# A change to a kernel

A Trainium2 kernel in raw Bass. Each change is traced through the code before it is run; then its result is given, and at the end why.

## The inputs

From the reference program:

~~~python
kernel_name = 'mk_vit_tower_d1_tok_img512_r4_fe20cc'
~~~

The reference program's inputs, by name, type and shape:

~~~text
x: float32 [8, 32, 32, 29]
L0_tok_W: float32 [29, 128]
L0_attn_Wq: float32 [128, 128]
L0_attn_bq: float32 [128]
L0_attn_Wk: float32 [128, 128]
L0_attn_bk: float32 [128]
L0_attn_Wv: float32 [128, 128]
L0_attn_bv: float32 [128]
L0_attn_Wo: float32 [128, 128]
L0_attn_bo: float32 [128]
L0_ffn_ln_scale: float32 [128]
L0_ffn_ln_bias: float32 [128]
L0_ffn_shared_in_w: float32 [512, 128]
L0_ffn_shared_out_w: float32 [128, 256]
L0_ffn_shared_out_b: float32 [128]
L0_ffn_expert_in_w: float32 [512, 128]
L0_ffn_expert_out_weight: float32 [8, 128, 256]
L0_ffn_expert_out_bias: float32 [8, 128]
L0_ffn_group_gate_w: float32 [2, 128]
L0_ffn_expert_gate_w: float32 [8, 128]
L0_ffn_group_bias: float32 [2]
L0_ffn_expert_bias: float32 [8]
~~~

## The kernel

This version passes the check below. Parts that the changes do not touch are left out, as marked.

~~~python
from contextlib import ExitStack
import numpy as np
import concourse.bass as bass
from concourse import mybir
F32 = mybir.dt.float32
F32R = mybir.dt.float32r
ALU = mybir.AluOpType
ACT = mybir.ActivationFunctionType
AX = mybir.AxisListType
P = 128
B, S, F = 8, 1024, 29
TILES = S // P
HALF = 512
HT = HALF // P
HEADS, DH = 8, 16
G4 = 4
HID = 256
EXPERTS, GROUPS, EG = 8, 2, 4
NGATE = GROUPS + EXPERTS
GATE_W = 32
ODD = 64
STACK = ODD + 3 * DH
SHIFT = P - 2
EPS = 1e-5
MASK = -100000.0
VW = 32
UNITS = [(0, 0), (1, 0), (0, 1), (1, 1)]
SCORE_STEPS = [(u, HT * half + t, j) for u, (g, half) in enumerate(UNITS) for t in range(HT) for j in range(G4)]
PROB_STEPS = [(u, kt) for u, (g, half) in enumerate(UNITS) for kt in range(HT * (half + 1))]
NS, NP_, NU = len(SCORE_STEPS), len(PROB_STEPS), len(UNITS)
UNIT_S = NS // NU
DIAG = [k for k, (u, kt) in enumerate(PROB_STEPS) if kt >= HT * UNITS[u][1]]
UNIT_LAST = [max(k for k, (u, _) in enumerate(PROB_STEPS) if u == v) for v in range(NU)]
KEYS_USED = max(k for k, (_, kt) in enumerate(PROB_STEPS) if kt < HT)
PT_SLOTS = 2
def prob_columns(k):
    u, kt = PROB_STEPS[k]
    q0 = max(0, kt * P - UNITS[u][1] * HALF)
    return q0, min(q0, HALF - 256)
def later(i):
    return not (isinstance(i, int) and i == 0)
IN_STEPS = [(kind, c, half) for half in range(2) for kind in (1, 0) for c in range(HID // P)]
NIN = len(IN_STEPS)
FRONT_STEPS = [("emb", 0), ("turn1", 0), ("q", 0), ("k", 0), ("v", 0), ("emb", 1), ("turn1", 1), ("q", 1), ("k", 1),
               ("v", 1)]
NF = len(FRONT_STEPS)
LN_STEPS = 2
COMBINE = 3
ROUTE = 20
def of_next_image(st):
    return (st[0] in ("emb", "turn1", "q", "k", "v") or st[0] == "score" and st[1] < 2 * UNIT_S or
            st[0] == "turn" and st[1] < 2)
# ... lines 53 to 63 left out
    for half in range(2):
# ... lines 65 to 71 left out
WEAVE = (
# ... lines 73 to 76 left out
def period(weave, woven):
    left = {name: iter(stream) for name, stream in woven.items()}
    return [next(left[name]) for name in weave]
PERIOD = period(WEAVE, streams())
FIRST = sorted((st for st in PERIOD if of_next_image(st)),
               key=lambda st: (3 if st[0] == "turn" or st[0] == "score" and st[1] >= 6 else
                               2 if st in (("q", 1), ("k", 1), ("v", 1)) else 1 if st[0] == "score" else 0))
LAST_WEAVE = (
# ... lines 85 to 88 left out
LAST = period(LAST_WEAVE, {name: [st for st in stream if not of_next_image(st)] for name, stream in streams().items()})
def build(nc, x_t, tok_w, pos, wq, wk, wv, wo, bq, bk, bv, bo, ln_s, ln_b, w_in, w_shared, w_expert, w_bias,
          w_gate, b_gate, out):
    with ExitStack() as ctx:
        def sb(name, shape, dt=F32):
            return ctx.enter_context(nc.sbuf_tensor(name, shape, dt))
        def sem(name):
            return ctx.enter_context(nc.semaphore(name))
        bank = [ctx.enter_context(nc.psum_tensor(f"bank{n}", [P, HALF], F32)) for n in (4, 5, 6, 7)]
        pair = [ctx.enter_context(nc.psum_tensor(f"pair{n}", [P, 2 * HALF], F32)) for n in range(2)]
# ... lines 99 to 125 left out
        zt_h, zt_l = sb("zt_h", [P, S], F32R), sb("zt_l", [P, S], F32R)
        qk_h, qk_l = sb("qk_h", [P, 2, S], F32R), sb("qk_l", [P, 2, S], F32R)
        v = sb("v", [P, TILES, HEADS, VW])
        q_stack = sb("q_stack", [P, 2, HEADS, HALF], F32R)
        k_stack = sb("k_stack", [P, HEADS // 2, S], F32R)
        mx = sb("mx", [P, NS])
        mrow_h, mrow_l = sb("mrow_h", [UNIT_S, NU, P], F32R), sb("mrow_l", [UNIT_S, NU, P], F32R)
        pt = sb("pt", [P, PT_SLOTS, G4, HALF])
        wex_sb = pt[:, 0, :, :].rearrange("p (c x) q -> p c (x q)", c=HID // P)
        win_sb = pt[:, 1, 0:2, :].rearrange("p x q -> p (x q)")
# ... lines 136 to 177 left out
        x_in = sem("x_in")
        front_mm = sem("front_mm")
        h_made = sem("h_made")
        zt_made, qk_made = sem("zt_made"), sem("qk_made")
# ... lines 182 to 187 left out
        zth_made, ztl_made = sem("zth_made"), sem("ztl_made")
        qkh_made, qkl_made = sem("qkh_made"), sem("qkl_made")
        v_made = sem("v_made")
        stack_in = [sem(f"stack_in_{half}") for half in range(2)]
        s_ready, s_taken = sem("scores_ready"), sem("scores_taken")
        m_turned, mh_made, ml_made = sem("max_turned"), sem("mh_made"), sem("ml_made")
        m_in = [sem(f"max_in_stack_{u}") for u in range(NU)]
        st_ready, exp_done, mask_done = sem("st_ready"), sem("exp_done"), sem("mask_done")
        pv_done, pv_taken = sem("pv_done"), sem("pv_taken")
        to_ready, rec_made, an_made = sem("to_ready"), sem("rec_made"), sem("an_made")
# ... lines 198 to 200 left out
        z2t_ready, z2t_made = sem("z2t_ready"), sem("z2t_made")
        z2h_made, z2l_made = sem("z2h_made"), sem("z2l_made")
        gl_ready, route_step, eexp_done = sem("gl_ready"), sem("route_step"), sem("eexp_done")
        in_ready, tanh_done, gate_made, hid_made = sem("in_ready"), sem("tanh_done"), sem("gate_made"), sem("hid_made")
        hidh_made, hidl_made = sem("hidh_made"), sem("hidl_made")
        cnt_ready, cnt_taken = sem("cnt_ready"), sem("cnt_taken")
        shared_ready, base_made = sem("shared_ready"), sem("base_made")
        ex_ready, sela_made, sel_made, weighted, ex_step = (
            sem(n) for n in ("ex_ready", "sela_made", "sel_made", "weighted", "ex_step"))
        out_done = [sem(f"out_done_{half}") for half in range(2)]
        zeroed, ident_made = sem("zeroed"), sem("ident_made")
        stacks_zeroed = sem("stacks_zeroed")
        out_v = out.rearrange("b (t p) c -> b p t c", p=P)
        CONSTS = 6
        def halfs(half):
            return slice(half * HALF, (half + 1) * HALF)
        def tiles(half):
            return slice(half * HT, (half + 1) * HT)
        def front_step(i, what, half):
            return i * NF + FRONT_STEPS.index((what, half)) + 1
        def slot_summed(i, q):
            return (i * TILES + q // 4 * HT - 1 + q % 4) * COMBINE
        def words(ap):
            return ap.bitcast(F32)
        block = ctx.enter_context(nc.Block())
        @block.sync
        def _(sp):
            def load_x(i):
                sp.dma_start(x_sb[:], x_t[:, bass.ds(i * S, S)]).then_inc(x_in, 16)
            load_x(0)
            for dst, src in ((tokw_sb, tok_w), (pos_sb, pos)):
                sp.dma_start(dst[:], src).then_inc(w_in0, 16)
            for dst, src in ((wq_sb, wq), (wk_sb, wk), (bq_sb, bq), (bk_sb, bk),
                             (wv_sb, wv), (bv_sb, bv), (bo_sb, bo)):
                sp.dma_start(dst[:], src).then_inc(w_in1, 16)
            for dst, src in ((wo_sb, wo), (lns_sb, ln_s), (lnb_sb, ln_b), (win_sb, w_in), (wshared_sb, w_shared),
                             (wex_sb, w_expert), (wbias_sb, w_bias), (wgate_sb, w_gate), (bgate_sb, b_gate)):
                sp.dma_start(dst if dst is win_sb or dst is wex_sb else dst[:], src).then_inc(w_in2, 16)
            sp.wait_ge(const_made, CONSTS)
            sp.wait_ge(stacks_zeroed, 3)
            for n in range(HEADS // 2):
                sp.dma_start(words(k_stack[SHIFT:P, n, :]), words(minus1.rearrange("r c n -> r (c n)"))).then_inc(ones_in, 16)
            def stacks(i, half, w):
                if w == 0:
                    sp.wait_ge(qkh_made, i * 4 + 2 * half + 2)
                    sp.wait_ge(qkl_made, i * 4 + 2 * half + 2)
                for n, part in enumerate((qk_h, (qk_h, qk_l)[w], (qk_l, qk_h)[w])):
                    for odd in range(2):
                        to = slice(odd * ODD + n * DH, odd * ODD + (n + 1) * DH)
                        stack = k_stack[to, :, halfs(half)] if w else q_stack[to, half, odd::2, :]
                        rows = part[odd * (P // 2):(odd + 1) * (P // 2), w, halfs(half)]
                        sp.dma_start(words(stack), words(rows)).then_inc(stack_in[half], 16)
            def maxima(i, u):
                g, half = UNITS[u]
                sp.wait_ge(ml_made, i * NU + u + 1)
                for row, part in ((SHIFT, mrow_h), (SHIFT + 1, mrow_l)):
                    dst = q_stack[row:row + 1, half, g * G4:(g + 1) * G4, :]
                    sp.dma_start(words(dst), words(part[:, u, :])).then_inc(m_in[u], 16)
            def store(i, half):
                sp.wait_ge(ex_step, (i * TILES + (half + 1) * HT) * COMBINE)
                sp.dma_start(out_v[i, :, tiles(half), :], acc[:, tiles(half), :]).then_inc(out_done[half], 16)
            def stage(i, st, loads=True):
                if st[0] == "turn":
                    maxima(i, st[1])
                elif st == ("k", 0):
                    stacks(i, 0, 0)
                    if not later(i):
                        stacks(i, 0, 1)
                elif st == ("k", 1):
                    stacks(i, 1, 0)
                    stacks(i, 1, 1)
                    if loads:
                        load_x(i + 1)
                elif st == ("combine", 3):
                    store(i, 0)
                elif st == ("combine", 7):
                    store(i, 1)
            def keys(i):
                sp.wait_ge(exp_done, i * NP_ * G4 + (KEYS_USED + 1) * G4)
                stacks(i + 1, 0, 1)
            def image(i, loads):
                for n, st in enumerate(PERIOD):
                    stage(i + of_next_image(st), st, loads)
                    if n == max(PERIOD.index(("k", 0)), PERIOD.index(("prob", KEYS_USED, G4 - 1))):
                        keys(i)
            for st in FIRST:
                stage(0, st)
            image(0, True)
            for i in range(1, B - 2):
                image(i, True)
            image(B - 2, False)
            for st in LAST:
                stage(B - 1, st)
            for half in range(2):
                sp.wait_ge(out_done[half], B * 16)
        @block.tensor
        def _(pe):
            def split_mm(dst, wh, wl, xh, xl, first=True, last=True):
                nc.tensor.matmul(dst, wh, xh, start=first, stop=False)
                nc.tensor.matmul(dst, wl, xh, start=False, stop=False)
                return nc.tensor.matmul(dst, wh, xl, start=False, stop=last)
            def front(i, kind, half):
                if kind == "emb":
                    pe.wait_ge(x_in, (i + 1) * 16)
                    if later(i) and half == 0:
                        pe.wait_ge(ml_made, i * NU)
                    if later(i) and half == 1:
                        pe.wait_ge(ant_made, i * 2)
                    for t in range(HT):
                        mm = nc.tensor.matmul((b7, b6)[half][:, t * P:(t + 1) * P],
                                              x_sb[:, (half * HT + t) * P:(half * HT + t + 1) * P],
                                              tokw_sb[:], start=True, stop=True)
                    mm.then_inc(front_mm, 1)
                if kind == "turn1":
                    pe.wait_ge(z_made, i * TILES + (half + 1) * HT)
                    if later(i) and half == 1:
                        pe.wait_ge(z2h_made, i * 2)
                    for t in range(HT):
                        mm = nc.tensor.transpose((b7, b6)[half][:, t * P:(t + 1) * P], z[:, half * HT + t, :], ident[:])
                    mm.then_inc(front_mm, 1)
                if kind in ("q", "k"):
                    w = "qk".index(kind)
                    pe.wait_ge(ztl_made, i * 2 + half + 1)
                    pe.wait_ge(zth_made, i * 2 + half + 1)
                    if w == 0 and half and later(i):
                        pe.wait_ge(route_step, (i * 2 - 1) * ROUTE + 1)
                    elif w == 0 and half:
                        pe.wait_ge(v_made, i * 2 + 1)
                    if w and half == 0:
                        pe.wait_ge(qkh_made, i * 4 + 1)
                    split_mm((b6 if half and w else b7)[:], wqk_h[:, w, :], wqk_l[:, w, :], zt_h[:, halfs(half)],
                             zt_l[:, halfs(half)]).then_inc(front_mm, 1)
                if kind == "v":
                    if half:
                        pe.wait_ge(qkh_made, i * 4 + 3)
                    elif later(i):
                        pe.wait_ge(base_made, i * 2 - 1)
                    else:
                        pe.wait_ge(qkh_made, i * 4 + 2)
                    for t in range(HT):
                        mm = nc.tensor.matmul(b7[:, t * P:(t + 1) * P],
                                              zt[:, (half * HT + t) * P:(half * HT + t + 1) * P],
                                              wv_sb[:], start=True, stop=True)
                    mm.then_inc(front_mm, 1)
            def score(i, s):
                u, t, j = SCORE_STEPS[s]
                hd = UNITS[u][0] * G4 + j
                if s == 0:
                    pe.wait_ge(stack_in[0], i * 192 + 192)
                    if later(i):
                        pe.wait_ge(exp_done, i * NP_ * G4)
                if s == UNIT_S:
                    pe.wait_ge(ml_made, i * NU + 1)
                if s == 2 * UNIT_S:
                    pe.wait_ge(stack_in[1], i * 192 + 192)
                    if later(i):
                        pe.wait_ge(sel_made, i * TILES)
                if s >= 2:
                    pe.wait_ge(s_taken, i * NS + s - 1)
                n = (t + 1) * P
                dst = pair[s % 2] if t >= HT else (b4, b5)[s % 2]
                for a, b in ([(0, max(256, n))] if n <= HALF else [(0, HALF), (HALF, max(HALF + 256, n))]):
                    mm = nc.tensor.matmul(dst[:, a:b], q_stack[0:STACK, t // HT, hd, t % HT * P:(t % HT + 1) * P],
                                          k_stack[0:STACK, hd // 2, a:b], start=True, stop=True)
                mm.then_inc(s_ready, 1)
            def turn(i, u):
                if u == 2 and later(i):
                    pe.wait_ge(cnt_taken, i * 2)
                if u == 2:
                    pe.wait_ge(v_made, i * 2 + 2)
                if u == 3:
                    pe.wait_ge(ml_made, i * NU + 3)
                pe.wait_ge(s_taken, i * NS + (u + 1) * UNIT_S)
                nc.tensor.transpose((b4 if u < 2 else b7)[0:UNIT_S, 0:P], mx[:, u * UNIT_S:(u + 1) * UNIT_S],
                                    ident[:]).then_inc(m_turned, 1)
            def prob(i, k, j):
                u, kt = PROB_STEPS[k]
                g, half = UNITS[u]
# ... lines 379 to 381 left out
                if k == 0 and j == 0:
                    pe.wait_ge(ml_made, i * NU + 2)
                p = k * G4 + j
                if p >= 2:
                    pe.wait_ge(exp_done, i * NP_ * G4 + p - 1)
                hd = g * G4 + j
                nc.tensor.matmul((b4, b5)[p % 2][:, c0:HALF], k_stack[:, hd // 2, kt * P:(kt + 1) * P],
                                 q_stack[:, half, hd, c0:HALF], start=True, stop=True).then_inc(st_ready, 1)
            def weigh(i, k):
                u, kt = PROB_STEPS[k]
                g, half = UNITS[u]
                q0, _ = prob_columns(k)
                pe.wait_ge(exp_done, i * NP_ * G4 + (k + 1) * G4)
                if k in DIAG:
                    pe.wait_ge(mask_done, i * len(DIAG) + DIAG.index(k) + 1)
                if kt == 0 and u == 0:
                    pe.wait_ge(v_made, i * 2 + 2)
                    pe.wait_ge(qkh_made, i * 4 + 4)
                    if later(i):
                        pe.wait_ge(base_made, i * 2)
                if kt == 0 and u > 0:
                    pe.wait_ge(pv_taken, i * NU + u)
                for j in range(G4):
                    mm = nc.tensor.matmul(b6[32 * j:32 * j + VW, q0:HALF], v[:, kt, g * G4 + j, :],
                                          pt[:, k % PT_SLOTS, j, q0:HALF], start=(kt == 0),
                                          stop=(kt == HT * (half + 1) - 1), tile_position=(0, 32 * j))
                mm.then_inc(pv_done, 1)
            def post(i, st, more):
                kind, half = st[0], st[1]
                if kind == "to":
                    pe.wait_ge(pv_taken, i * NU + 2 * half + 2)
                    if half == 0:
                        pe.wait_ge(s_taken, (i + 1) * NS)
                    elif more:
                        pe.wait_ge(v_made, (i + 1) * 2 + 1)
                    else:
                        pe.wait_ge(base_made, i * 2 + 1)
                    for n in range(2):
                        for m in range(2):
                            t = half * HT + 2 * n + m
                            for g in range(2):
                                to = m * 256 + g * P
                                dst = (b6, b7)[n][:, to:to + P] if half else pair[0][:, n * HALF + to:n * HALF + to + P]
                                mm = nc.tensor.transpose(dst, ot[:, g, t * P:(t + 1) * P], ident[:])
                        mm.then_inc(to_ready, 1)
                if kind == "ant":
                    pe.wait_ge(an_made, i * HT + 2 * half + 2)
                    for t in range(HT):
                        mm = nc.tensor.transpose((b6 if half else pair[1])[:, t * P:(t + 1) * P],
                                                 an[:, half * HT + t, :], ident[:])
                    mm.then_inc(ant_ready, 1)
                if kind == "oproj":
                    pe.wait_ge(ant_made, i * 2 + half + 1)
                    for t in range(HT):
                        tt = half * HT + t
                        dst = b7[:, t * P:(t + 1) * P] if half else pair[1][:, HALF + t * P:HALF + (t + 1) * P]
                        mm = nc.tensor.matmul(dst, ant[:, tt * P:(tt + 1) * P], wo_sb[:], start=True, stop=True)
                    mm.then_inc(o_ready, 1)
                if kind == "z2t":
                    pe.wait_ge(z2_made, i * TILES + (half + 1) * HT)
                    if half and more:
                        pe.wait_ge(h_made, (i + 1) * 2 + 2)
                    for t in range(HT):
                        mm = nc.tensor.transpose((b6 if half else pair[0])[:, t * P:(t + 1) * P],
                                                 z2[:, half * HT + t, :], ident[:])
                    mm.then_inc(z2t_ready, 1)
                if kind == "gates":
                    pe.wait_ge(z2t_made, i * 2 + half + 1)
                    for t in range(HT):
                        tt = half * HT + t
                        to = (0 if half else HALF) + t * GATE_W
                        mm = nc.tensor.matmul((b7 if half else pair[0])[:, to:to + GATE_W],
                                              z2t[:, tt * P:(tt + 1) * P], wgate_sb[:], start=True, stop=True)
                    mm.then_inc(gl_ready, 1)
            def forward(i, st, more):
# ... lines 457 to 478 left out
                elif kind == "counts":
                    half = st[1]
                    pe.wait_ge(route_step, (i * 2 + half + 1) * ROUTE)
                    if half == 0 and more:
                        pe.wait_ge(qkh_made, (i + 1) * 4 + 2)
                    elif half == 0:
                        pe.wait_ge(ml_made, (i + 1) * NU)
# ... lines 486 to 490 left out
                elif kind == "shared":
# ... lines 492 to 494 left out
                    if half and more:
                        pe.wait_ge(qkh_made, (i + 1) * 4 + 4)
                    elif half:
                        pe.wait_ge(z2h_made, i * 2 + 2)
# ... lines 499 to 526 left out
            def stage(i, st, more=True):
                if st[0] == "score":
                    score(i, st[1])
                elif st[0] == "turn":
                    turn(i, st[1])
                elif st[0] == "prob":
                    prob(i, st[1], st[2])
                elif st[0] == "weigh":
                    weigh(i, st[1])
                elif of_next_image(st):
                    front(i, st[0], st[1])
                elif st[0] in ("in", "counts", "shared", "expert"):
                    forward(i, st, more)
                elif st[0] != "combine":
                    post(i, st, more)
            def image(i):
                for st in PERIOD:
                    stage(i + of_next_image(st), st)
# ... lines 545 to 561 left out
        def _(dve):
            def front(i, kind, half):
                if kind == "emb":
                    dve.wait_ge(front_mm, front_step(i, "emb", half))
                    nc.vector.tensor_tensor(h[:, tiles(half), :], (b7, b6)[half][:].rearrange("p (t c) -> p t c", c=P),
                                            pos_sb[:, tiles(half), :], ALU.add).then_inc(h_made, 1)
                    dve.wait_ge(h_made, i * 2 + half + 1)
                    for t in range(half * HT, (half + 1) * HT):
                        nc.vector.bn_stats(stats[:, t, :], h[:, t, :]).then_inc(stat1, 1)
                    dve.wait_ge(stat1, i * TILES + (half + 1) * HT)
                    for t in range(half * HT, (half + 1) * HT):
                        nc.vector.bn_aggr(mv[:, t, :], stats[:, t, :]).then_inc(mv_made, 1)
                if kind == "turn1":
                    dve.wait_ge(rs_made, i * 2 + half + 1)
                    for t in range(half * HT, (half + 1) * HT):
                        nc.vector.tensor_scalar(z[:, t, :], h[:, t, :], mv[:, t, 0:1], rs1[:, t:t + 1],
                                                ALU.subtract, ALU.mult).then_inc(z_made, 1)
                if kind == "v":
                    dve.wait_ge(front_mm, front_step(i, "v", half))
                    bias = bv_sb[:].rearrange("p (h d) -> p h d", d=DH).unsqueeze(1)
                    nc.vector.tensor_tensor(v[:, tiles(half), :, 0:DH],
                                            b7[:].rearrange("p (t h d) -> p t h d", h=HEADS, d=DH),
                                            bias.to_broadcast([P, HT, HEADS, DH]), ALU.add).then_inc(v_made, 1)
            def maxima_split(i, u):
                dve.wait_ge(m_turned, i * NU + u + 1)
                src = (b4 if u < 2 else b7)[0:UNIT_S, 0:P]
                nc.vector.tensor_copy(mrow_h[:, u, :], src).then_inc(mh_made, 1)
                dve.wait_ge(mh_made, i * NU + u + 1)
                nc.vector.tensor_tensor(mrow_l[:, u, :], src, mrow_h[:, u, :].bitcast(F32),
                                        ALU.subtract).then_inc(ml_made, 1)
            def score(i, s):
                u, t, j = SCORE_STEPS[s]
                n = (t + 1) * P
                col = u * UNIT_S + j * HT + t % HT
                dve.wait_ge(s_ready, i * NS + s + 1)
                src = (pair[s % 2] if t >= HT else (b4, b5)[s % 2])[:, 0:n]
                nc.vector.tensor_tensor_reduce(src, src, causal[:, S - n:S], 1.0, -3.0e38, ALU.add, ALU.max,
                                               mx[:, col:col + 1]).then_inc(s_taken, 1)
            def post(i, st):
                kind, half = st[0], st[1]
                if kind == "to":
                    for m in range(2):
                        n = 2 * half + m
                        dve.wait_ge(to_ready, i * HT + n + 1)
                        src = ((b6, b7)[m][:] if half else pair[0][:, m * HALF:(m + 1) * HALF]).rearrange(
                            "p (k w) -> p k w", w=VW)
                        rc = rec[:, 2 * n:2 * n + 2, :].rearrange("p t h -> p (t h)")
                        nc.vector.reciprocal(rc, src[:, :, DH]).then_inc(rec_made, 1)
                        dve.wait_ge(rec_made, i * HT + n + 1)
                        nc.vector.tensor_tensor(an[:, 2 * n:2 * n + 2, :].rearrange("p t (h d) -> p (t h) d", d=DH),
                                                src[:, :, 0:DH], rc.unsqueeze(2).to_broadcast([P, 2 * HEADS, DH]),
                                                ALU.mult).then_inc(an_made, 1)
                if kind == "oproj":
                    dve.wait_ge(hb_made, i * 2 + half + 1)
                    if later(i):
                        dve.wait_ge(out_done[half], i * 16)
                    src = b7[:] if half else pair[1][:, HALF:2 * HALF]
                    dve.wait_ge(o_ready, i * 2 + half + 1)
                    nc.vector.tensor_tensor(h2[:, tiles(half), :], src.rearrange("p (t c) -> p t c", c=P),
                                            h[:, tiles(half), :], ALU.add).then_inc(h2_made, 1)
                    dve.wait_ge(h2_made, i * 2 + half + 1)
                    for t in range(half * HT, (half + 1) * HT):
                        nc.vector.bn_stats(stats2[:, t, :], h2[:, t, :]).then_inc(stat2, 1)
                    dve.wait_ge(stat2, i * TILES + (half + 1) * HT)
                    for t in range(half * HT, (half + 1) * HT):
                        nc.vector.bn_aggr(mv2[:, t, :], stats2[:, t, :]).then_inc(mv2_made, 1)
                if kind == "z2t":
                    dve.wait_ge(ln2_step, (i * 2 + half + 1) * LN_STEPS)
                    for t in range(half * HT, (half + 1) * HT):
                        nc.vector.tensor_scalar(z2[:, t, :], h2[:, t, :], mv2[:, t, 0:1], rs2[:, t:t + 1],
                                                ALU.subtract, ALU.mult).then_inc(z2_made, 1)
                if kind == "route":
                    route(i, half, st[2])
            def route(i, half, part):
                base = (i * 2 + half) * ROUTE
                T = tiles(half)
                def needs(n):
                    dve.wait_ge(route_step, base + n)
                def step(ins):
                    ins.then_inc(route_step, 1)
                def over_i(ap):
                    return ap.unsqueeze(2).to_broadcast([P, HT, EG, EG])
                def over_j(ap):
                    return ap.unsqueeze(3).to_broadcast([P, HT, EG, EG])
                def square(ap):
                    return ap[:, T, :].rearrange("p t (i j) -> p t i j", j=EG)
                gmb = gm[:, T, :].unsqueeze(3).to_broadcast([P, HT, GROUPS, EG])
                if part == 0:
                    dve.wait_ge(gl_ready, i * 2 + half + 1)
                    src = (b7[:, 0:HT * GATE_W] if half else pair[0][:, HALF:HALF + HT * GATE_W])
                    step(nc.vector.tensor_tensor(gl[:, T, :], src.rearrange("p (t n) -> p t n", n=GATE_W)[:, :, 0:NGATE],
                                                 bgate_sb[:].unsqueeze(1).to_broadcast([P, HT, NGATE]), ALU.add))
# ... lines 654 to 661 left out
                    needs(5)
                    step(nc.vector.tensor_reduce(emax[:, T], esel[:, T, :], AX.X, ALU.max))
                    step(nc.vector.tensor_tensor(square(cmp_gt), over_i(esel[:, T, :]), over_j(esel[:, T, :]), ALU.is_gt))
                    step(nc.vector.tensor_tensor(square(cmp_eq), over_i(esel[:, T, :]), over_j(esel[:, T, :]), ALU.is_equal))
                    needs(6)
                    step(nc.vector.tensor_tensor(esub[:, T, :], esel[:, T, :], emax[:, T].unsqueeze(2).to_broadcast(
                        [P, HT, EG]), ALU.subtract))
                if part == 1:
                    needs(9)
                    step(nc.vector.tensor_tensor(cmp_tie[:, T, :], cmp_eq[:, T, :], tri[:].unsqueeze(1).to_broadcast(
# ... lines 672 to 679 left out
                    step(nc.vector.tensor_tensor(cnt[:, T, 0:EXPERTS].rearrange("p t (g e) -> p t g e", e=EG),
                                                 top[:, T, :].unsqueeze(2).to_broadcast([P, HT, GROUPS, EG]), gmb, ALU.mult))
                if part == 2:
                    needs(14)
                    dve.wait_ge(eexp_done, i * 2 + half + 1)
# ... lines 685 to 695 left out
            def forward(i, st):
                kind = st[0]
                if kind == "in":
                    q, second = st[1:]
                    ex, c, half = IN_STEPS[q]
                    if not second:
                        return
                    ab = pair[q % 2]
                    if later(i) or q:
                        dve.wait_ge(hid_made, i * NIN + q)
                    if q % 4 < 2 and (later(i) or half):
                        dve.wait_ge(ex_step, slot_summed(i, q))
                    dve.wait_ge(tanh_done, i * NIN + q + 1)
                    dve.wait_ge(in_ready, (i * NIN + q + 1) * 2)
                    nc.vector.scalar_tensor_tensor(from_dve[:, q % 2, :], from_act[:, q % 2, :], 1.0, ab[:, 0:HALF],
                                                   ALU.add, ALU.mult).then_inc(gate_made, 1)
                    dve.wait_ge(gate_made, i * NIN + q + 1)
                    if ex and (later(i) or half):
                        dve.wait_ge(hidl_made, i * 4 + 2 * half)
                    elif later(i) or half:
                        dve.wait_ge(shared_ready, i * 2 + half)
                    nc.vector.scalar_tensor_tensor(hid[:, ex, c, :], from_dve[:, q % 2, :], 0.5,
                                                   ab[:, HALF:2 * HALF], ALU.mult, ALU.mult).then_inc(hid_made, 1)
                elif kind == "shared":
                    half = st[1]
                    dve.wait_ge(shared_ready, i * 2 + half + 1)
                    nc.vector.tensor_tensor(acc[:, tiles(half), :], (b7, b6)[half][:].rearrange("p (t c) -> p t c", c=P),
                                            h2[:, tiles(half), :], ALU.add).then_inc(base_made, 1)
                elif kind == "expert":
                    t, second = st[1:]
                    slot = t % 2
                    if not second:
                        return
                    if t % HT == 0:
                        dve.wait_ge(hid_made, i * NIN + (t // HT + 1) * 4)
                        dve.wait_ge(route_step, (i * 2 + t // HT + 1) * ROUTE)
                    elif t % HT >= 2:
                        dve.wait_ge(ex_step, (i * TILES + t - 1) * COMBINE)
                    dve.wait_ge(sela_made, i * TILES + t + 1)
                    dve.wait_ge(ex_ready, (i * TILES + t + 1) * GROUPS)
                    nc.vector.scalar_tensor_tensor(from_dve[:, slot, :], pair[slot][:, HALF:2 * HALF], gm[:, t, 1:2],
                                                   from_act[:, slot, :], ALU.mult, ALU.add).then_inc(sel_made, 1)
            def stage(i, st):
                if st[0] == "score":
                    score(i, st[1])
                elif st[0] == "turn":
                    maxima_split(i, st[1])
                elif of_next_image(st):
                    front(i, st[0], st[1])
                elif st[0] == "combine":
                    pass
                elif st[0] in ("in", "counts", "shared", "expert"):
                    forward(i, st)
                else:
                    post(i, st)
            def image(i):
                for st in PERIOD:
                    stage(i + of_next_image(st), st)
            nc.vector.memset(words(k_stack[:, 0:2, :]), 0.0).then_inc(stacks_zeroed, 1)
            dve.wait_ge(w_in0, 2 * 16)
            stage(0, FIRST[0])
            dve.wait_ge(w_in1, 7 * 16)
            for n, w in enumerate((wq_sb, wk_sb)):
                nc.vector.tensor_copy(wqk_h[:, n, :], w[:]).then_inc(wsplit_qk, 1)
            dve.wait_ge(wsplit_qk, 2)
            for n, w in enumerate((wq_sb, wk_sb)):
                nc.vector.tensor_tensor(wqk_l[:, n, :], w[:], wqk_h[:, n, :].bitcast(F32),
                                        ALU.subtract).then_inc(wsplit_qk, 1)
            stage(0, FIRST[1])
            nc.vector.memset(words(k_stack[:, 2:, :]), 0.0).then_inc(stacks_zeroed, 1)
            dve.wait_ge(const_made, CONSTS)
            for st in FIRST[2:]:
                stage(0, st)
            dve.wait_ge(w_in2, 9 * 16)
            image(0)
            for i in range(1, B - 1):
                image(i)
            for st in LAST:
                stage(B - 1, st)
        @block.scalar
        def _(act):
            def front(i, kind, half):
                if kind == "turn1":
                    if later(i):
                        act.wait_ge(z2l_made, i * 2 - 1 + half)
                    act.wait_ge(front_mm, front_step(i, "turn1", half))
                    src = (b7, b6)[half]
                    nc.scalar.copy(zt[:, halfs(half)], src[:]).then_inc(zt_made, 1)
                    nc.scalar.copy(zt_h[:, halfs(half)], src[:]).then_inc(zth_made, 1)
                if kind in ("q", "k"):
                    w = "qk".index(kind)
                    src, bias = (b6 if half and w else b7), (bq_sb, bk_sb)[w]
                    act.wait_ge(front_mm, front_step(i, kind, half))
                    nc.scalar.activation(qk[:, w, halfs(half)], src[:], ACT.Identity,
                                         bias=bias[:, 0:1]).then_inc(qk_made, 1)
                    nc.scalar.activation(qk_h[:, w, halfs(half)], src[:], ACT.Identity,
                                         bias=bias[:, 0:1]).then_inc(qkh_made, 1)
            def take(i, u):
                g, half = UNITS[u]
                act.wait_ge(pv_done, i * NP_ + UNIT_LAST[u] + 1)
                nc.scalar.copy(ot[:, g, halfs(half)], b6[:]).then_inc(pv_taken, 1)
            def prob(i, k, j):
                u, kt = PROB_STEPS[k]
                q0, _ = prob_columns(k)
                if j == 0 and (k >= PT_SLOTS or later(i)):
                    act.wait_ge(pv_done, i * NP_ + max(0, k - PT_SLOTS + 1))
                p = k * G4 + j
                act.wait_ge(st_ready, i * NP_ * G4 + p + 1)
                nc.scalar.activation(pt[:, k % PT_SLOTS, j, q0:HALF], (b4, b5)[p % 2][:, q0:HALF], ACT.Exp,
                                     scale=0.25).then_inc(exp_done, 1)
            def post(i, st):
                kind, half = st[0], st[1]
                if kind == "ant":
                    act.wait_ge(ant_ready, i * 2 + half + 1)
                    nc.scalar.copy(ant[:, halfs(half)], b6[:] if half else pair[1][:, 0:HALF]).then_inc(ant_made, 1)
                if kind == "z2t":
                    src = b6[:] if half else pair[0][:, 0:HALF]
                    act.wait_ge(z2t_ready, i * 2 + half + 1)
                    for dst, made in ((z2t, z2t_made), (z2t_h, z2h_made)):
                        nc.scalar.activation(dst[:, halfs(half)], src, ACT.Identity, bias=lnb_sb[:, 0:1],
                                             scale=lns_sb[:, 0:1]).then_inc(made, 1)
                if kind == "route" and st[2] == 0:
                    act.wait_ge(route_step, (i * 2 + half) * ROUTE + 9)
                    nc.scalar.activation(eprob[:, tiles(half), :], esub[:, tiles(half), :], ACT.Exp).then_inc(eexp_done, 1)
            def forward(i, st):
                kind = st[0]
                if kind == "in":
                    q, second = st[1:]
                    half = IN_STEPS[q][2]
                    if not second:
                        if q % 4 < 2 and (later(i) or half):
                            act.wait_ge(ex_step, slot_summed(i, q))
                        act.wait_ge(in_ready, (i * NIN + q) * 2 + 1)
                        nc.scalar.activation(from_act[:, q % 2, :], pair[q % 2][:, 0:HALF], ACT.Tanh,
                                             scale=0.5).then_inc(tanh_done, 1)
                        return
                    if IN_STEPS[q - 1][0] == 1 and q % 4:
                        _, c, half = IN_STEPS[q - 1]
                        act.wait_ge(hid_made, i * NIN + q)
                        if later(i) or half:
                            act.wait_ge(ex_ready, (i * TILES + half * HT) * GROUPS)
                        nc.scalar.copy(hid_h[:, c, :], hid[:, 1, c, :]).then_inc(hidh_made, 1)
                elif kind == "expert":
                    t, second = st[1:]
                    slot = t % 2
                    if second:
                        return
                    if t % HT >= 2:
                        act.wait_ge(ex_step, (i * TILES + t - 1) * COMBINE)
                    act.wait_ge(ex_ready, (i * TILES + t) * GROUPS + 1)
                    if t % HT == 0:
                        act.wait_ge(route_step, (i * 2 + t // HT + 1) * ROUTE)
                    nc.scalar.mul(from_act[:, slot, :], pair[slot][:, 0:HALF], gm[:, t, 0:1]).then_inc(sela_made, 1)
                elif kind == "combine":
                    t = st[1]
                    act.wait_ge(sel_made, i * TILES + t + 1)
                    for e in range(EG):
                        part = slice(e * P, (e + 1) * P)
                        nc.scalar.mul(from_act[:, t % 2, part], from_dve[:, t % 2, part],
                                      wsel[:, t, e:e + 1]).then_inc(weighted, 1)
                elif kind == "counts":
                    half = st[1]
                    act.wait_ge(cnt_ready, i * 2 + half + 1)
                    if later(i) or half:
                        act.wait_ge(base_made, i * 2 + half)
                    nc.scalar.copy(cnt_t[:], b7[0:EXPERTS + 1, :]).then_inc(cnt_taken, 1)
            def stage(i, st):
                if st[0] == "prob":
                    prob(i, st[1], st[2])
                elif st[0] == "take":
                    take(i, st[1])
                elif st[0] in ("turn1", "q", "k"):
                    front(i, st[0], st[1])
                elif st[0] in ("in", "counts", "expert", "combine"):
                    forward(i, st)
                elif st[0] in ("ant", "z2t", "route"):
                    post(i, st)
            def image(i):
                for st in PERIOD:
                    stage(i + of_next_image(st), st)
            act.wait_ge(w_in1, 7 * 16)
            for st in FIRST:
                stage(0, st)
            act.wait_ge(w_in2, 9 * 16)
            nc.scalar.copy(win_h[:], win_sb).then_inc(wsplit_h, 1)
            nc.scalar.copy(wex_h[:], wex_sb).then_inc(wsplit_h, 1)
            image(0)
            for i in range(1, B - 1):
                image(i)
            for st in LAST:
                stage(B - 1, st)
        @block.gpsimd
        def _(pool):
            nc.gpsimd.memset(half_pow[:], -0.5).then_inc(const_made, 1)
            nc.gpsimd.memset(ident[:], 0.0).then_inc(zeroed, 1)
            pool.wait_ge(zeroed, 1)
            nc.gpsimd.affine_select(out=ident[:], in_=ident[:], compare_op=ALU.not_equal, fill=1.0, base=0,
                                    pattern=[[-1, P]], channel_multiplier=1).then_inc(ident_made, 1)
            nc.gpsimd.memset(words(q_stack[:]), 0.0).then_inc(stacks_zeroed, 1)
            pool.wait_ge(const_made, 1)
            def constants():
                nc.gpsimd.memset(causal[:], 0.0).then_inc(zeroed, 1)
                nc.gpsimd.memset(tri[:], 1.0).then_inc(zeroed, 1)
                nc.gpsimd.memset(v[:], 0.0).then_inc(zeroed, 1)
                pool.wait_ge(zeroed, 4)
                nc.gpsimd.affine_select(out=causal[:, S - P:S], in_=causal[:, S - P:S], compare_op=ALU.is_ge,
                                        fill=MASK, base=0, pattern=[[-1, P]],
                                        channel_multiplier=1).then_inc(const_made, 1)
                nc.gpsimd.affine_select(out=tri[:].rearrange("p (i j) -> p i j", j=EG),
                                        in_=tri[:].rearrange("p (i j) -> p i j", j=EG), compare_op=ALU.is_gt,
                                        fill=0.0, base=0, pattern=[[1, EG], [-1, EG]],
                                        channel_multiplier=0).then_inc(const_made, 1)
                nc.gpsimd.memset(v[:, :, :, DH:DH + 1], 1.0).then_inc(const_made, 1)
                nc.gpsimd.memset(words(minus1), -1.0).then_inc(const_made, 1)
                nc.gpsimd.memset(cnt[:, :, EXPERTS:EXPERTS + 1], 1.0).then_inc(const_made, 1)
            def front(i, kind, half):
                if kind == "emb":
                    pool.wait_ge(mv_made, i * TILES + (half + 1) * HT)
                    nc.gpsimd.tensor_scalar(var1[:, tiles(half)], mv[:, tiles(half), 1], EPS, None,
                                            ALU.add).then_inc(var_made, 1)
                    pool.wait_ge(var_made, i * 2 + half + 1)
                    nc.gpsimd.tensor_tensor(rs1[:, tiles(half)], var1[:, tiles(half)], half_pow[:, tiles(half)],
                                            ALU.pow).then_inc(rs_made, 1)
                if kind == "turn1":
                    pool.wait_ge(zth_made, i * 2 + half + 1)
                    nc.gpsimd.tensor_tensor(zt_l[:, halfs(half)], zt[:, halfs(half)], zt_h[:, halfs(half)].bitcast(F32),
                                            ALU.subtract).then_inc(ztl_made, 1)
                if kind in ("q", "k"):
                    w = "qk".index(kind)
                    pool.wait_ge(qkh_made, i * 4 + 2 * half + w + 1)
                    nc.gpsimd.tensor_tensor(qk_l[:, w, halfs(half)], qk[:, w, halfs(half)],
                                            qk_h[:, w, halfs(half)].bitcast(F32), ALU.subtract).then_inc(qkl_made, 1)
                if kind == "v":
                    pool.wait_ge(z_made, i * TILES + (half + 1) * HT)
                    nc.gpsimd.tensor_tensor(h[:, tiles(half), :], h[:, tiles(half), :],
                                            bo_sb[:].unsqueeze(1).to_broadcast([P, HT, P]), ALU.add).then_inc(hb_made, 1)
            def mask(i, k):
                q0, _ = prob_columns(k)
                pool.wait_ge(exp_done, i * NP_ * G4 + (k + 1) * G4)
                d = pt[:, k % PT_SLOTS, :, q0:q0 + P]
                nc.gpsimd.affine_select(out=d, in_=d, compare_op=ALU.is_ge, fill=0.0, base=0,
                                        pattern=[[0, G4], [1, P]], channel_multiplier=-1).then_inc(mask_done, 1)
            def post(i, st):
                kind, half = st[0], st[1]
                T = tiles(half)
                if kind == "oproj":
                    pool.wait_ge(mv2_made, i * TILES + (half + 1) * HT)
                    nc.gpsimd.tensor_scalar(var2[:, T], mv2[:, T, 1], 1.0 + EPS, EPS * EPS, ALU.mult,
                                            ALU.add).then_inc(ln2_step, 1)
                    pool.wait_ge(ln2_step, (i * 2 + half) * LN_STEPS + 1)
                    nc.gpsimd.tensor_tensor(rs2[:, T], var2[:, T], half_pow[:, T], ALU.pow).then_inc(ln2_step, 1)
                if kind == "z2t":
                    pool.wait_ge(z2h_made, i * 2 + half + 1)
                    nc.gpsimd.tensor_tensor(z2t_l[:, halfs(half)], z2t[:, halfs(half)],
                                            words(z2t_h[:, halfs(half)]), ALU.subtract).then_inc(z2l_made, 1)
            def split_hidden(i, q):
                ex, c, half = IN_STEPS[q - 1]
                if ex and q % 4:
                    pool.wait_ge(hidh_made, i * 4 + 2 * half + c + 1)
                    nc.gpsimd.tensor_tensor(hid_l[:, c, :], hid[:, 1, c, :], words(hid_h[:, c, :]),
                                            ALU.subtract).then_inc(hidl_made, 1)
            def combine(i, t):
                slot, done = t % 2, (i * TILES + t) * COMBINE
                four, two = from_act[:, slot, :], from_dve[:, slot, 0:2 * P]
                pool.wait_ge(weighted, (i * TILES + t + 1) * EG)
                nc.gpsimd.tensor_tensor(two, four[:, 0:2 * P], four[:, 2 * P:4 * P], ALU.add).then_inc(ex_step, 1)
                if t % HT == 0:
                    pool.wait_ge(base_made, i * 2 + t // HT + 1)
                pool.wait_ge(ex_step, done + 1)
                nc.gpsimd.tensor_tensor(acc[:, t, :], acc[:, t, :], two[:, 0:P], ALU.add).then_inc(ex_step, 1)
                pool.wait_ge(ex_step, done + 2)
                nc.gpsimd.tensor_tensor(acc[:, t, :], acc[:, t, :], two[:, P:2 * P], ALU.add).then_inc(ex_step, 1)
            def stage(i, st):
                if st[0] == "prob":
                    if st[1] in DIAG and st[2] == G4 - 1:
                        mask(i, st[1])
                elif st[0] == "combine":
                    combine(i, st[1])
                elif st[0] in ("emb", "turn1", "q", "k", "v"):
                    front(i, st[0], st[1])
                elif st[0] == "in" and st[2]:
                    split_hidden(i, st[1])
                elif st[0] in ("oproj", "z2t"):
                    post(i, st)
            def image(i):
                for st in PERIOD:
                    stage(i + of_next_image(st), st)
            stage(0, FIRST[0])
# ... lines 984 to 996 left out
def position_table():
    import math
    position = np.arange(2 * S, dtype=np.float32)[:, None]
    div_term = np.exp(np.arange(0, P, 2, dtype=np.float32) * (-math.log(10000.0) / P))
    pe = np.zeros((2 * S, P), dtype=np.float32)
    pe[:, 0::2] = np.sin(position * div_term)
    pe[:, 1::2] = np.cos(position * div_term)
    return np.ascontiguousarray(pe[:S].reshape(TILES, P, P).transpose(1, 0, 2))
def kernel(**inputs):
# ... lines 1006 to 1009 left out
    a = {k: _np.asarray(w) for k, w in inputs.items()}
    def rows(w):
        return _np.broadcast_to(w[None, :], (P, w.shape[0]))
    def column(w):
        return w.reshape(P, 1)
    def by_pairs(w):
        w = w.reshape(-1, HEADS // 2, 2, DH)
        return w.transpose(0, 2, 3, 1).reshape(-1, P)
    laid = {
# ... lines 1019 to 1022 left out
        "bq": column(by_pairs(a["L0_attn_bq"])), "bk": column(by_pairs(a["L0_attn_bk"])),
        "bv": rows(a["L0_attn_bv"]), "bo": rows(a["L0_attn_bo"]),
        "ln_s": column(a["L0_ffn_ln_scale"]), "ln_b": column(a["L0_ffn_ln_bias"]),
        "w_in": _np.concatenate([a["L0_ffn_shared_in_w"], a["L0_ffn_expert_in_w"]], 0).T,
# ... lines 1027 to 1035 left out
    for name, w in laid.items():
        w = _np.ascontiguousarray(w)
        arrays[name] = w
        args.append(nc.dram_tensor(name, w.shape, _mybir.dt.from_np(w.dtype), kind="ExternalInput").ap())
    args.append(nc.dram_tensor("out", (B, S, P), _mybir.dt.float32, kind="ExternalOutput").ap())
# ... lines 1041 to 1044 left out
~~~

## The check

Each version is built for the chip and then run in the instruction-level simulator with its race detector on. The run must end, and the outputs must be finite and agree with the reference within bounds. A version can fail by a data race, a semaphore race, a deadlock, NaN or inf, wrong values, a read of memory that it has not written, or a refusal by the build. The simulator fills memory that was never written with NaN and refuses most reads of bytes that still belong to an earlier tile.

## Change 1, to the kernel above

~~~diff
--- before.py
+++ after.py
@@ -240,16 +240,16 @@
             sp.wait_ge(stacks_zeroed, 3)
             for n in range(HEADS // 2):
                 sp.dma_start(words(k_stack[SHIFT:P, n, :]), words(minus1.rearrange("r c n -> r (c n)"))).then_inc(ones_in, 16)
-            def stacks(i, half, w):
-                if w == 0:
-                    sp.wait_ge(qkh_made, i * 4 + 2 * half + 2)
-                    sp.wait_ge(qkl_made, i * 4 + 2 * half + 2)
-                for n, part in enumerate((qk_h, (qk_h, qk_l)[w], (qk_l, qk_h)[w])):
+            def queries(i, half):
+                sp.wait_ge(qkh_made, i * 4 + 2 * half + 1)
+                sp.wait_ge(qkl_made, i * 4 + 2 * half + 1)
+                if half and later(i):
+                    sp.wait_ge(st_ready, i * NP_ * G4)
+                for n, part in enumerate((qk_h, qk_h, qk_l)):
                     for odd in range(2):
                         to = slice(odd * ODD + n * DH, odd * ODD + (n + 1) * DH)
-                        stack = k_stack[to, :, halfs(half)] if w else q_stack[to, half, odd::2, :]
-                        rows = part[odd * (P // 2):(odd + 1) * (P // 2), w, halfs(half)]
-                        sp.dma_start(words(stack), words(rows)).then_inc(stack_in[half], 16)
+                        rows = part[odd * (P // 2):(odd + 1) * (P // 2), 0, halfs(half)]
+                        sp.dma_start(words(q_stack[to, half, odd::2, :]), words(rows)).then_inc(stack_in[half], 16)
             def maxima(i, u):
                 g, half = UNITS[u]
                 sp.wait_ge(ml_made, i * NU + u + 1)
@@ -263,26 +263,19 @@
                 if st[0] == "turn":
                     maxima(i, st[1])
                 elif st == ("k", 0):
-                    stacks(i, 0, 0)
-                    if not later(i):
-                        stacks(i, 0, 1)
+                    queries(i, 0)
                 elif st == ("k", 1):
-                    stacks(i, 1, 0)
-                    stacks(i, 1, 1)
+                    queries(i, 1)
                     if loads:
+                        sp.wait_ge(front_mm, front_step(i, "emb", 1))
                         load_x(i + 1)
                 elif st == ("combine", 3):
                     store(i, 0)
                 elif st == ("combine", 7):
                     store(i, 1)
-            def keys(i):
-                sp.wait_ge(exp_done, i * NP_ * G4 + (KEYS_USED + 1) * G4)
-                stacks(i + 1, 0, 1)
             def image(i, loads):
-                for n, st in enumerate(PERIOD):
+                for st in PERIOD:
                     stage(i + of_next_image(st), st, loads)
-                    if n == max(PERIOD.index(("k", 0)), PERIOD.index(("prob", KEYS_USED, G4 - 1))):
-                        keys(i)
             for st in FIRST:
                 stage(0, st)
             image(0, True)
@@ -790,6 +783,16 @@
                                          bias=bias[:, 0:1]).then_inc(qk_made, 1)
                     nc.scalar.activation(qk_h[:, w, halfs(half)], src[:], ACT.Identity,
                                          bias=bias[:, 0:1]).then_inc(qkh_made, 1)
+            def keys(i, half):
+                act.wait_ge(qkh_made, i * 4 + 2 * half + 2)
+                act.wait_ge(qkl_made, i * 4 + 2 * half + 2)
+                if later(i):
+                    act.wait_ge(st_ready, (i - 1) * NP_ * G4 + (NP_ if half else KEYS_USED + 1) * G4)
+                for n, part in enumerate((qk_h, qk_l, qk_h)):
+                    for odd in range(2):
+                        to = slice(odd * ODD + n * DH, odd * ODD + (n + 1) * DH)
+                        rows = part[odd * (P // 2):(odd + 1) * (P // 2), 1, halfs(half)]
+                        act.dma_start(words(k_stack[to, :, halfs(half)]), words(rows)).then_inc(stack_in[half], 16)
             def take(i, u):
                 g, half = UNITS[u]
                 act.wait_ge(pv_done, i * NP_ + UNIT_LAST[u] + 1)
@@ -866,16 +869,22 @@
                     take(i, st[1])
                 elif st[0] in ("turn1", "q", "k"):
                     front(i, st[0], st[1])
+                elif st == ("v", 1):
+                    keys(i, 1)
                 elif st[0] in ("in", "counts", "expert", "combine"):
                     forward(i, st)
                 elif st[0] in ("ant", "z2t", "route"):
                     post(i, st)
             def image(i):
-                for st in PERIOD:
+                for n, st in enumerate(PERIOD):
                     stage(i + of_next_image(st), st)
+                    if n == max(PERIOD.index(("k", 0)) + 6, PERIOD.index(("prob", KEYS_USED, G4 - 1))):
+                        keys(i + 1, 0)
             act.wait_ge(w_in1, 7 * 16)
             for st in FIRST:
                 stage(0, st)
+                if st == ("k", 0):
+                    keys(0, 0)
             act.wait_ge(w_in2, 9 * 16)
             nc.scalar.copy(win_h[:], win_sb).then_inc(wsplit_h, 1)
             nc.scalar.copy(wex_h[:], wex_sb).then_inc(wsplit_h, 1)
~~~

### Trace

1. The diff, hunk by hunk.
 - SP: `stacks` becomes `queries(i, half)`, writing only `q_stack`. Its waits fall from `i*4+2*half+2` to `+1`, and `st_ready` is added for half 1.
 - SP `stage` and `image`: the k_stack writes and `keys` are removed. `load_x` gains a `front_mm` wait.
 - ACT: a new `keys(i, half)` issues six DMAs into `k_stack`, on `stack_in[half]`.
 - ACT `stage`, `image` and the FIRST loop: `keys(i,1)` at `("v",1)`, `keys(i+1,0)` inside the period, and `keys(0,0)` after FIRST's `("k",0)`.

2. Counts on `stack_in`. `queries` gives 3 x 2 x 16 = 96 and `keys` gives 96, so 192 per image and half. Score 0 waits `stack_in[0] >= i*192+192` and score 32 waits the same on `stack_in[1]`: 192 for image 0, 768 for image 3, 1536 for image 7. All twelve DMAs must land in full.
 Could increments of image i+1 fill in for image i? `queries(i+1,0)` needs `qkh_made` (i+1)*4+1. That needs the next image's q matmul, gated through `zt` by `z2l_made` of image i. That in turn follows `pv_taken`, hence the probs and the scores that waited on the earlier total. The mixing is excluded for half 0. For half 1 the `zt` copy needs `z2l_made >= (i+1)*2`, which is after all of image i's scores and probs.

3. Source rows of `queries`. `qk_h` and `qk_l` at w = 0 are made as counts i*4+1 (half 0) and i*4+3 (half 1), given the order q0, k0, q1, k1 on ACT and Pool. The new thresholds name exactly those, so no row is read early.

4. Overwrite of `q_stack`. Half 0 of image i-1 is last read by probs of units 0 and 1. `qkh_made` i*4+1 follows `act.wait_ge(z2l_made, i * 2 - 1 + half)`, and that z2 half came from `to` half 0, which waited on `pv_taken` for both units. Half 1 has the explicit `st_ready >= i*96`, with NP_ = 4+4+8+8 = 24 steps of 4 probs. Rows 126 and 127, written by `maxima`, are not among rows 0..47 and 64..111.

5. Overwrite of `k_stack` in later images. KEYS_USED is 19 (unit 3 starts at k = 16, kt = 3). `keys(i,0)` waits `(i-1)*96+80`, so prob matmuls 0..79 have completed. Probs 80..95 read kt 4..7, the other half's columns. The replaced wait was on `exp_done`, but the operand read ends with the matmul, so `st_ready` suffices. `keys(i,1)` waits all 96. Image 7 waits 656 and 672.

6. `load_x(i+1)`. `front_step(i,"emb",1)` is i*10+6, the last emb reading `x_sb`. For image 0 that is 6. Nothing overwrites x early; loads are made for 1, then 2 to 7.

7. ACT queue blocking. `keys(i,1)` follows ACT's own k1, whose input already depends on every earlier prob, and Pool's k1 subtraction stands earlier in the period. `keys(i+1,0)` stands at least six places after k0. Whether score 0 lies between depends on `streams` and WEAVE, which are left out, so no deadlock is claimed. ACT is an HWDGE issuer and source and destination are both viewed as F32, so the DMAs are legal. Source [64 rows, 512] is laid as four heads' 16-row groups into [16, 4, 512], as before.

8. Start-up: who else writes `k_stack`? DVE does `memset(words(k_stack[:, 0:2, :]), 0.0)` first and `memset(words(k_stack[:, 2:, :]), 0.0)` after `stage(0, FIRST[1])`. SP reaches its stack writes only after `sp.wait_ge(stacks_zeroed, 3)`, and formerly the key rows were under that wait too. ACT has no such wait: before FIRST it only has `act.wait_ge(w_in1, 7 * 16)`.
 Does the chain to `keys(0,0)` order both memsets anyway?

9. FIRST sorts emb, turn1, q0, k0, v0 with key 0, and `front_step` counts by FRONT_STEPS order, so FIRST[0] is ("emb",0) and FIRST[1] is ("turn1",0). DVE's program is then: memset of slots 0-1, emb 0, weight splits, turn1 0 (`z_made` to 4), memset of slots 2-3, `const_made` wait, the rest.
 The first memset precedes `h_made` and `z_made`, with same-queue order on the strict-FIFO VectorE. The second memset is issued after the `z_made` increments.

10. Chain to the DMA: `z_made` 4, PE turn1, ACT `zth_made` 1, Pool `ztl_made` 1, PE q0, ACT `qkh_made` 1, PE k0, ACT `qkh_made` 2, Pool `qkl_made` 2, then ACT's `keys(0,0)`. `later(0)` is false, so no `st_ready` wait applies. DVE contributes nothing after `z_made` 4: its stages for q0 and k0 do nothing. The second memset's own signal is its `stacks_zeroed` increment, and no printed ACT, PE or Pool line on this chain waits for it or for a later DVE increment.
 PE's and Pool's start lines are left out. Their visible needs are the weight splits, `ident` and the constants, none of which implies the second memset.

11. Bytes in common: the memset covers slots 2 and 3, all 128 partitions, all 1024 columns. `keys(0,0)` writes `k_stack[to, :, 0:512]`, all four slots, rows 0..47 and 64..111. Two writes to the same bytes have no order. The memset runs 2048 fp32 per partition, a couple of microseconds at most, and the chain above probably takes longer, so values may well come out right; the ordering is still missing.
 `keys(0,1)` after v1 is further on: k1 needs `zt` half 1, from DVE's turn1 half 1, which DVE issues after the second memset. That one is ordered.

12. Weighing: counts, later-image overwrites, `load_x` and `q_stack` hold. The one break is in image 0, between DVE's memset of `k_stack[:, 2:, :]` and ACT's key DMAs, because the `stacks_zeroed` wait stayed on SP. It holds on every schedule as a missing order and is met before any score. The forecast is a data race, short of an unseen start-up wait on PE or Pool.

Verdict before the run: it fails with a data race (chance of passing: 20 in 100).

### Result

The version failed with a data race.

~~~text
RaceCondition: Single-core race (core 0)
WRITE(k_stack) without proper synchronization with prior op WRITE(k_stack) which is DVE instruction #19, but this WRITE is only synchronized with DVE instructions through #18. The current op is SDMA packets on HWDGE queue of Activation (qActDynamicHW) engines 0,1,2,3,4,5,6,7,8,9,10,11,12,13,14,15 (#0 on engine 0).
Prior Instruction I-7072 : DVE Memset out=[dt.float32@k_stack_set+2048:[[4096, 128], [1, 2048]]] mode=Const constant=0  update:S[stacks_zeroed]++1
Current Instruction I-10311 : ACT DMACopy wait:S[qkl_made]>=2 out=[dt.float32@k_stack_set:[[4096, 16], [1024, 4], [1, 512]]] in=[dt.float32@qk_h_set+1024:[[2048, 64], [1, 1], [1, 512]]] queue=qActDynamicHW mode=Copy oob_is_err=True cce_op=AluOpType.bypass single_packet=False ant_dge_precooked=False  update:S[stack_in_0]+=16
~~~

## Trying a fix

Step 11 found it, with steps 8 to 10. DVE instruction #19 is the memset of slots 2 and 3 (`k_stack_set+2048`); the current op is a `keys(0, 0)` DMA, which waits `qkl_made` 2 and is ordered only through #18. ACT must wait for `stacks_zeroed`.

~~~diff
--- before.py
+++ after.py
@@ -885,4 +885,5 @@
                 stage(0, st)
                 if st == ("k", 0):
+                    act.wait_ge(stacks_zeroed, 3)
                     keys(0, 0)
             act.wait_ge(w_in2, 9 * 16)
~~~

Count 3 includes both DVE memsets and the Pool memset of `q_stack`, so every first key DMA, and ACT's later ones in queue order, follows the zeroing. None of the three memsets needs anything from ACT, so the wait adds no cycle. The remaining risk is a fault that the early stop hid: the place of `keys(i + 1, 0)` against score 0 in the left-out weave, or the shared counts of `stack_in`. Passing is likely. Chance of passing: 87 in 100.

The patched version passed the check.

The run confirms that the added wait closes the race and that neither a deadlock nor a hidden second fault appears in the simulator; the patched version was not run on a chip. The patch cures the fault and keeps the key DMAs on ACT. Count 3 also holds the first of them behind Pool's memset of `q_stack`, which they do not touch, as SP's wait did before the change. No other printed place needs mending.

## Why change 1 failed

The rule, from the message and the code: a write to bytes that an earlier op wrote must be ordered after it, between two engines by a semaphore chain. Before the change SP issued the key DMAs after `sp.wait_ge(stacks_zeroed, 3)`, and that wait stayed on SP.

The Trainium skill's overview says engines synchronize only through semaphores, so the missing order is real on a chip: a memset landing late would zero keys. Whether bytes would be lost on a chip was not run.

The trace in hindsight. Steps 8 to 11 decided it: the missing `stacks_zeroed` wait, the chain that ends at `z_made` 4, and the shared slots 2 and 3.

Step 9 inferred the place of ("turn1", 0) as FIRST[1] from `front_step`, since `streams` and WEAVE are left out. The count agrees with it: 1 memset, 9 ops of emb, 4 weight-split ops and 4 `tensor_scalar` make 18 before the second memset. Step 10 had to leave open PE's and Pool's unseen start lines; the run shows that no wait in them orders this pair. Step 7's order around score 0 also rested on left-out lines; the patched version ends without deadlock in the simulator. No second fault showed.

To carry over. When DMAs move to another engine's queue, list the one-time start-up waits that stood earlier on the old queue, such as one for the zeroing of the destination. Check that the new queue has each wait or a chain that implies it, tracing the chain to the exact instruction it reaches.
